# A change to a kernel

A Trainium2 kernel in raw Bass. Each change is traced through the code before it is run; then its result is given, and at the end why.

## The inputs

From the reference program:

~~~python
kernel_name = 'mk_seq_postln_d2_jaxref_r8_d3d2a6'
~~~

The reference program's inputs, by name, type and shape:

~~~text
L0_attn_x: float32 [2, 512, 512]
L0_attn_w_qkv: float32 [512, 768]
L0_attn_w_o: float32 [512, 512]
L0_ffn_bases: int8 [4, 512, 512]
L0_ffn_alphas: float32 [4, 512, 1]
L1_attn_in_proj_w: float32 [18560, 512]
L1_attn_conv_w: float32 [10240, 1, 4]
L1_attn_conv_b: float32 [10240]
L1_attn_dt_bias: float32 [128]
L1_attn_A_log: float32 [128]
L1_attn_D: float32 [128]
L1_attn_norm_w: float32 [8192]
L1_attn_out_w: float32 [512, 8192]
L1_ffn_base_W: float32 [512, 512]
L1_ffn_gate_W: float32 [28, 512]
L1_ffn_lora_A: float32 [28, 8, 512]
L1_ffn_lora_B: float32 [28, 512, 8]
~~~

## The kernel

This version passes the check below. Parts that the changes do not touch are left out, as marked.

~~~python
from contextlib import ExitStack
import numpy as np
import concourse.bass as bass
from concourse import mybir
F32 = mybir.dt.float32
F32R = mybir.dt.float32r
BF16 = mybir.dt.bfloat16
I8 = mybir.dt.int8
U32 = mybir.dt.uint32
ALU = mybir.AluOpType
ACT = mybir.ActivationFunctionType
AX_X = mybir.AxisListType.X
P = 128
SEQS, SEQ, DIM = 2, 512, 512
CHUNKS = SEQS * SEQ // P
CPS = SEQ // P
KT = DIM // P
EPS = 1e-5
HEADS, KV_HEADS, HD = 32, 8, 16
REP = HEADS // KV_HEADS
GROUP_COLS = (REP + 2) * HD
SCALE = HD ** -0.5
MASKED = -1e30
QUANT = 4
SSM_HEADS, HEAD_P, STATE, GROUPS, TAPS = 128, 64, 128, 8, 4
INNER = SSM_HEADS * HEAD_P
UNIT_HEADS = SSM_HEADS // GROUPS // 2
UNIT = UNIT_HEADS * HEAD_P
UT = UNIT // P
GROUP_W = INNER // GROUPS
STEPS = 2 * CHUNKS
SMALL = UT * (TAPS + 1) + UT
EXPERTS, RANK = 28, 8
LORA = EXPERTS * RANK
LORA_SCALE = 16 / RANK
SIDE = EXPERTS + LORA
class Named:
    def __init__(self, nc, ctx):
        self.nc, self.ctx = nc, ctx
    def sb(self, name, shape, dt=F32, side=None):
        return self.ctx.enter_context(self.nc.sbuf_tensor(name, shape, dt, side=side))
    def ps(self, name, shape, dt=F32):
        return self.ctx.enter_context(self.nc.psum_tensor(name, shape, dt))
    def sem(self, name):
        return self.ctx.enter_context(self.nc.semaphore(name))
def wait(eng, sem, value):
    if not (isinstance(value, int) and value <= 0):
        eng.wait_ge(sem, value)
def indexed(ap, g, ahead=0):
    i = g + ahead
    sub = ap[i:i + 1] if isinstance(i, int) else ap[bass.ds(i, 1)]
    return sub if len(sub.shape) == 2 else sub.rearrange("a p n -> (a p) n")
def over(ap, n):
    p, a = ap.shape
    return ap.unsqueeze(2).to_broadcast([p, a, n])
def split_product(pe, dst, left, right, tiles, stop=True):
    for k in range(tiles):
        for n_, (a, b) in enumerate(((0, 0), (0, 1), (1, 0))):
            last = pe.matmul(dst, left[a](k), right[b](k), start=k == 0 and n_ == 0, stop=stop and k == tiles - 1 and n_ == 2)
    return last
def attention(nc, d, keep):
    with ExitStack() as ctx:
        n = Named(nc, ctx)
        attn, ident, wq_t = keep["attn"], keep["ident"], keep["wq_t"]
        ITS = SEQS * KV_HEADS
        PAIRS = REP // 2
        HROWS = 3 * HD
        ROWS = 2 * HROWS
        MAX_AT = ROWS
        STACK = ROWS + 4
        VCOLS = P // REP
        xT = n.sb("xT0", [P, KT, SEQS * SEQ])
        wqkv = n.sb("wqkv", [P, KT, KV_HEADS * GROUP_COLS])
        qkv = n.sb("qkv", [P, ITS, CPS, GROUP_COLS])
        cos = n.sb("cos", [P, CPS, HD // 2])
        sin = n.sb("sin", [P, CPS, HD // 2])
        bases = n.sb("bases", [P, KT, QUANT, DIM], I8)
        alphas = n.sb("alphas", [P, QUANT, DIM])
        wtmp = n.sb("wtmp", [P, DIM])
        ident_b = n.sb("ident_b", [P, P], BF16)
        mask_b = n.sb("mask_b", [P, P], BF16)
        prod = n.sb("rope_prod", [P, 4, CPS, REP + 1, HD // 2])
        one = n.sb("one", [P, 2, HD])
        select = n.sb("head_select", [P, 2])
        select_max = n.sb("max_select", [P, 2])
        q_rot = n.sb("q_rot", [P, CPS, REP, HD])
        k_rot = n.sb("k_rot", [P, CPS, HD])
        qs = n.sb("q_split", [P, 2, CPS, REP, HROWS], F32R)
        ks = n.sb("k_split", [P, 2, CPS, 2, HROWS], F32R)
        vs = n.sb("v_ones", [P, 2, CPS, VCOLS])
        mx = n.sb("max_cols", [P, CPS, PAIRS, 64], F32R)
        qT = n.sb("qT", [P, 2, PAIRS, SEQ], F32R)
# ... lines 93 to 98 stand in the diff
        x0, wo, wo_parts = keep["x0"], keep["acc"][:, 0:KT], keep["wo_parts"]
        pF = n.ps("pF", [P, 4, 512])
        pK = n.ps("pK", [P, 3, 512])
        pO = n.ps("pO", [P, 512])
        in_first, in_second = [n.sem(f"in_first{k}") for k in range(KT)], n.sem("in_second")
        in_tab, in_q = n.sem("in_tab"), n.sem("in_q")
        in_wo, in_x0, wo_high, wo_low = n.sem("in_wo"), n.sem("in_residual"), n.sem("w_o_high_done"), n.sem("w_o_low_done")
        consts, weight = n.sem("consts"), n.sem("weight_steps")
        proj_done, proj_out = n.sem("proj_done"), n.sem("proj_out")
        rope, v_done = n.sem("rope_steps"), n.sem("v_ones_done")
        f_done, f_act, f_dve = n.sem("fill_done"), n.sem("fill_out_act"), n.sem("fill_out_dve")
        max_high, max_done = n.sem("max_high"), n.sem("max_done")
        k_done, exp_done, pv_done = n.sem("key_scores"), n.sem("exp_done"), n.sem("pv_done")
# ... lines 112 to 118 stand in the diff
        BY_DVE = [w for w in BODY if w[0] in ("q", "max")]
        HEADS_K = REP * 3
        assert len(BODY) % 4 == 0 and HEADS_K % 3 == 0
        def bank(what):
            return BODY.index(what) % 4
        def filled(it, what):
            return len(BODY) * (it + 1) + BODY.index(what)
        def out_of(it, what):
            if what[0] == "mx":
                return f_act, 2 * it + 2
            if what[0] == "k":
                return f_act, 2 * it + 3
            return f_dve, (it + 1) * len(BY_DVE) + BY_DVE.index(what) + 1
        def claimed(it, what):
            p = BODY.index(what) - 4
            if p < 0:
                it, p = it - 1, p + len(BODY)
            return out_of(it, BODY[p])
        def bodies(eng, body):
            for par in range(2):
                body(par, par)
            with eng.Fori(1, ITS // 2 - 1) as pair:
                for par in range(2):
                    body(pair * 2 + par, par)
            for par in range(2):
                body(ITS - 2 + par, par)
        def more(it):
            return not (isinstance(it, int) and it == ITS - 1)
        K_UNITS = [[(0, 0)], [(1, 0), (3, 3 * P)], [(2, 0)]]
        BLOCK_AT = {0: 0, 1: 512, 3: 512 + 3 * P, 2: 1024}
        with nc.Block() as block:
            @block.sync
            def _(sp):
                for k in range(KT):
                    sp.dma_start(xT[:, k, 0:SEQ], d["xT"][k * P:(k + 1) * P, 0:SEQ]).then_inc(in_first[k], 16)
                    sp.dma_start(wqkv[:, k], d["wqkv"][k * P:(k + 1) * P, :]).then_inc(in_first[k], 16)
                sp.dma_start(xT[:, :, SEQ:], d["xT"].rearrange("(k p) t -> p k t", p=P)[:, :, SEQ:]).then_inc(in_second, 16)
                sp.dma_start(cos[:], d["cos"]).then_inc(in_tab, 16)
                sp.dma_start(sin[:], d["sin"]).then_inc(in_tab, 16)
                sp.dma_start(bases[:], d["bases"].rearrange("(k p) q o -> p k q o", p=P)).then_inc(in_q, 16)
                sp.dma_start(alphas[:].rearrange("p q o -> p (q o)"),
                             d["alphas"].to_broadcast([P, QUANT * DIM])).then_inc(in_q, 16)
                sp.dma_start(wo, d["w_o"].rearrange("(k p) n -> p k n", p=P)).then_inc(in_wo, 16)
                sp.dma_start(x0[:], d["x"].rearrange("(c p) n -> p c n", p=P)).then_inc(in_x0, 16)
                sp.wait_ge(in_x0, 16)
            @block.tensor
            def _(pe):
                width = KV_HEADS * GROUP_COLS
                for c in range(CHUNKS):
                    if c == CPS:
                        pe.wait_ge(in_second, 16)
                    if c >= 2:
                        pe.wait_ge(proj_out, c - 1)
                    for lo, hi in ((0, 512), (512, width)):
                        for k in range(KT):
                            if c == 0 and lo == 0:
                                pe.wait_ge(in_first[k], 32)
                            last = pe.matmul(pF[:, 2 * (c % 2) + lo // 512, 0:hi - lo], xT[:, k, c * P:(c + 1) * P],
                                             wqkv[:, k, lo:hi], start=k == 0, stop=k == KT - 1)
                    last.then_inc(proj_done, 1)
                pe.wait_ge(proj_out, CHUNKS)
                pe.wait_ge(consts, CONSTS)
                def flip_q(b, par, j):
                    for c in range(CPS):
                        src = qs[:, par, c, 2 * j:2 * j + 2].rearrange("p h n -> p (h n)")
                        last = pe.transpose(pF[0:ROWS, b, c * P:(c + 1) * P], src.bitcast(F32), ident[:])
                    last.then_inc(f_done, 1)
                def flip_k(b, par):
                    for c in range(CPS):
                        src = ks[:, par, c].rearrange("p u n -> p (u n)")
                        last = pe.transpose(pF[0:ROWS, b, c * P:(c + 1) * P], src.bitcast(F32), ident[:])
                    last.then_inc(f_done, 1)
                def flip_max(b):
                    for c in range(CPS):
                        src = mx[:, c].rearrange("p j n -> p (j n)")[:, 0:68]
                        last = pe.transpose(pF[0:68, b, c * P:(c + 1) * P], src.bitcast(F32), ident[:])
                    last.then_inc(f_done, 1)
                def for_maxima(b, par, u):
# ... lines 197 to 206 stand in the diff
                        wait(pe, exp_done, it * HEADS_K + r * 3 + u - 2)
                        for j, at in unit:
                            wide = (CPS - j) * P
                            pe.matmul(pK[:, u, at:at + wide], kT[0:STACK, par, r % 2, j * P:(j + 1) * P],
                                      qT[0:STACK, par, r // 2, j * P:], start=True, stop=False)
                            last = pe.matmul(pK[:, u, at:at + P], mask_b[:], ident_b[:], start=False, stop=True)
                        last.then_inc(k_done, 1)
                def values(it, par):
                    pe.wait_ge(exp_done, it * HEADS_K + HEADS_K)
                    pe.wait_ge(v_done, it + 1)
                    wait(pe, norm_done, it)
                    for j in range(CPS):
                        at = BLOCK_AT[j]
                        for r in range(REP):
                            last = pe.matmul(pO[r * VCOLS:(r + 1) * VCOLS, j * P:], vs[:, par, j],
                                             probsT[:, r, at:at + (CPS - j) * P], start=j == 0, stop=j == CPS - 1)
                    last.then_inc(pv_done, 1)
                def flip_o(it):
                    pe.wait_ge(o_out, it + 1)
                    for c in range(CPS):
                        last = pe.transpose(pO[:, c * P:(c + 1) * P], oT[:, c * P:(c + 1) * P], ident[:])
                    last.then_inc(o_flipped, 1)
                def stacks(it, par, claim):
                    pe.wait_ge(rope, (it + 2) * ROPE)
                    for j in range(PAIRS):
                        flip_q(claim(("q", j)), 1 - par, j)
                    flip_k(claim(("k", 0)), 1 - par)
                def claim_first(what):
                    p = BODY.index(what) - 4
                    if p > 0:
                        pe.wait_ge(*out_of(-1, BODY[p]))
                    return bank(what)
                stacks(-1, 1, claim_first)
                pe.wait_ge(*out_of(-1, ("q", 1)))
                pe.wait_ge(*out_of(-1, ("k", 0)))
                for u in range(len(UNITS)):
                    for_maxima(claim_first(("max", u)), 0, u)
                def body(it, par):
                    ahead = more(it)
                    def claim(what):
                        pe.wait_ge(*claimed(it, what))
                        return bank(what)
                    def maxima(lo, hi):
                        for u in range(lo, hi):
                            for_maxima(claim(("max", u)), 1 - par, u)
                    pe.wait_ge(max_done, it + 1)
                    flip_max(claim(("mx", 0)))
                    if ahead:
                        stacks(it, par, claim)
                    if not (isinstance(it, int) and it == 0):
                        flip_o(it - 1)
                    pe.wait_ge(*out_of(it, ("mx", 0)))
                    key_scores(it, par, 0)
                    if ahead:
                        pe.wait_ge(*out_of(it, ("q", 1)))
                        pe.wait_ge(*out_of(it, ("k", 0)))
                        maxima(0, 4)
                    key_scores(it, par, 1)
                    if ahead:
                        maxima(4, 7)
                    key_scores(it, par, 2)
                    if ahead:
                        maxima(7, 10)
                    key_scores(it, par, 3)
                    if ahead:
                        maxima(10, len(UNITS))
                    values(it, par)
                bodies(pe, body)
                flip_o(ITS - 1)
            @block.scalar
            def _(act):
                for c in range(CHUNKS):
                    act.wait_ge(proj_done, c + 1)
                    src = pF[:, 2 * (c % 2):2 * (c % 2) + 2].rearrange("p a n -> p (a n)")[:, 0:KV_HEADS * GROUP_COLS]
                    act.activation(qkv[:, c // CPS * KV_HEADS:(c // CPS + 1) * KV_HEADS, c % CPS],
                                   src.rearrange("p (g n) -> p g n", g=KV_HEADS), ACT.Copy).then_inc(proj_out, 1)
                act.wait_ge(in_wo, 16)
                for k in range(KT):
                    act.activation(wo_parts[0][:, k], wo[:, k], ACT.Copy).then_inc(wo_high, 1)
                act.wait_ge(consts, CONSTS)
                def masked_keys(it, par):
                    act.wait_ge(f_done, filled(it, ("k", 0)))
                    for v in range(2):
                        m = act.activation(kT[0:ROWS, 1 - par, v], pF[0:ROWS, bank(("k", 0))], ACT.Copy,
                                           scale=select[0:ROWS, v:v + 1])
                    m.then_inc(f_act, 1)
                def empty_o(it):
                    act.wait_ge(pv_done, it + 1)
                    wait(act, o_flipped, it)
                    act.activation(oT[:], pO[:], ACT.Copy).then_inc(o_out, 1)
                masked_keys(-1, 1)
                def body(it, par):
                    act.wait_ge(f_done, filled(it, ("mx", 0)))
                    for j in range(PAIRS):
                        m = act.activation(qT[MAX_AT:STACK, par, j], pF[64 * j:64 * j + 4, bank(("mx", 0))], ACT.Copy)
                    m.then_inc(f_act, 1)
                    if not (isinstance(it, int) and it == 0):
                        empty_o(it - 1)
                    if more(it):
                        masked_keys(it, par)
                    wait(act, pv_done, it)
                    for r in range(REP):
                        for u in range(3):
                            act.wait_ge(k_done, it * HEADS_K + r * 3 + u + 1)
                            wide = 2 * P if u == 2 else 4 * P
                            act.activation(probsT[:, r, u * 512:u * 512 + wide], pK[:, u, 0:wide], ACT.Exp,
                                           scale=SCALE).then_inc(exp_done, 1)
                bodies(act, body)
                empty_o(ITS - 1)
            @block.vector
            def _(dve):
                dve.wait_ge(in_q, 32)
                done = 0
                for k in range(KT):
                    for q in range(QUANT):
                        dst = wq_t[:, k] if q == 0 else wtmp[:]
                        if done:
                            dve.wait_ge(weight, done)
                        dve.tensor_tensor(dst, alphas[:, q], bases[:, k, q], ALU.mult).then_inc(weight, 1)
                        done += 1
                        if q:
                            dve.wait_ge(weight, done)
                            dve.tensor_tensor(wq_t[:, k], wq_t[:, k], wtmp[:], ALU.add).then_inc(weight, 1)
                            done += 1
                for k in range(KT):
                    dve.wait_ge(wo_high, k + 1)
                    dve.tensor_tensor(wo_parts[1][:, k], wo[:, k], wo_parts[0][:, k].bitcast(F32), ALU.subtract).then_inc(wo_low, 1)
                def read_fill(it, what, par):
                    dve.wait_ge(f_done, filled(it, what))
                    kind, i = what
# ... lines 337 to 344 stand in the diff
                    dve.wait_ge(*out_of(it, AHEAD[-1]))
                    at = mx[:, :, :, 0:4].rearrange("p c j (h two) -> p (c j) h two", two=2)
                    src = top[:].rearrange("p c (j h) -> p (c j) h", h=2)
                    high, low = at[:, :, :, 0], at[:, :, :, 1]
                    dve.tensor_scalar(high, src, -1.0, None, ALU.mult).then_inc(max_high, 1)
                    dve.wait_ge(max_high, it + 2)
                    dve.scalar_tensor_tensor(low, src, -1.0, high.bitcast(F32), ALU.mult, ALU.subtract).then_inc(max_done, 1)
                def normalise(it):
                    dve.wait_ge(o_flipped, it + 1)
                    o = pO[:].rearrange("p (a e) -> p a e", e=VCOLS)
                    dve.reciprocal(inv[:], o[:, :, HD]).then_inc(inv_done, 1)
                    dve.wait_ge(inv_done, it + 1)
                    if isinstance(it, int):
                        dst = attn[:, :, it, :]
                    else:
                        dst = attn[:, :, bass.ds(it, 1), :].rearrange("p c a n -> p c (a n)")
                    dve.tensor_tensor(dst.rearrange("p c (r e) -> p c r e", r=REP),
                                      o[:, :, 0:HD].rearrange("p (c r) e -> p c r e", r=REP),
                                      inv[:].rearrange("p (c r) -> p c r", r=REP).unsqueeze(3).to_broadcast([P, CPS, REP, HD]),
                                      ALU.mult).then_inc(norm_done, 1)
                dve.wait_ge(consts, CONSTS)
                for what in BY_DVE:
                    read_fill(-1, what, 0)
                columns(-1)
                def body(it, par):
                    if more(it):
                        for what in BY_DVE[0:PAIRS]:
                            read_fill(it, what, 1 - par)
                    if not (isinstance(it, int) and it == 0):
                        normalise(it - 1)
                    if more(it):
                        for what in BY_DVE[PAIRS:]:
                            read_fill(it, what, 1 - par)
                        columns(it)
                bodies(dve, body)
                normalise(ITS - 1)
            @block.gpsimd
            def _(pool):
                pool.memset(ident[:], 0.0).then_inc(consts, 1)
                pool.memset(mask_b[:], 0.0).then_inc(consts, 1)
                pool.memset(one[:], 1.0).then_inc(consts, 1)
                pool.memset(select[:], 1.0).then_inc(consts, 1)
                pool.memset(select_max[:], 1.0).then_inc(consts, 1)
                pool.memset(mx[:].rearrange("p c j n -> p (c j n)").bitcast(F32), 0.0).then_inc(consts, 1)
                pool.memset(vs[:].rearrange("p a c e -> p (a c e)"), 0.0).then_inc(consts, 1)
                pool.wait_ge(consts, 7)
                pool.affine_select(out=ident[:], in_=ident[:], compare_op=ALU.not_equal, fill=1.0, base=0,
                                   pattern=[[-1, P]], channel_multiplier=1).then_inc(consts, 1)
                pool.affine_select(out=mask_b[:], in_=mask_b[:], compare_op=ALU.is_ge, fill=MASKED, base=0,
                                   pattern=[[-1, P]], channel_multiplier=1).then_inc(consts, 1)
                for sel, first in ((select, HROWS), (select_max, MAX_AT + 2)):
                    pool.affine_select(out=sel[:, 0:1], in_=sel[:, 0:1], compare_op=ALU.is_gt, fill=0.0, base=first,
                                       pattern=[[1, 1]], channel_multiplier=-1).then_inc(consts, 1)
# ... lines 398 to 407 stand in the diff
                        src = qkv[:, it]
                    else:
                        src = qkv[:, bass.ds(it, 1)].rearrange("p a c n -> p (a c) n")
                    heads = src[:, :, 0:(REP + 1) * HD].rearrange("p c (h i two) -> p c h i two", h=REP + 1, two=2)
                    even, odd = heads[:, :, :, :, 0], heads[:, :, :, :, 1]
                    shape = [P, CPS, REP + 1, HD // 2]
                    co = cos[:].unsqueeze(2).to_broadcast(shape)
                    si = sin[:].unsqueeze(2).to_broadcast(shape)
                    base = it * ROPE
                    if isinstance(it, int) and it < 2:
                        pool.wait_ge(proj_out, CPS if it == 0 else CHUNKS)
                    wait(pool, rope, base)
                    for n_, (a, t) in enumerate(((even, co), (odd, si), (even, si), (odd, co))):
                        pool.tensor_tensor(prod[:, n_], a, t, ALU.mult).then_inc(rope, 1)
                    pool.wait_ge(rope, base + 4)
                    for at, (a, b, op) in enumerate(((0, 1, ALU.subtract), (2, 3, ALU.add))):
                        q_out = q_rot[:].rearrange("p c h (i two) -> p c h i two", two=2)[:, :, :, :, at]
                        k_out = k_rot[:].rearrange("p c (i two) -> p c i two", two=2)[:, :, :, at]
                        pool.tensor_tensor(q_out, prod[:, a, :, 0:REP], prod[:, b, :, 0:REP], op).then_inc(rope, 1)
                        pool.tensor_tensor(k_out, prod[:, a, :, REP], prod[:, b, :, REP], op).then_inc(rope, 1)
                    pool.wait_ge(rope, base + 8)
                    if not (isinstance(it, int) and it < 2):
                        pool.wait_ge(f_done, filled(it - 3, ("k", 0)))
                    q_in = q_rot[:].rearrange("p c h e -> p (c h) e")
                    q_parts = qs[:, par].rearrange("p c h n -> p (c h) n")
                    k_parts = ks[:, par].rearrange("p c u n -> p c (u n)").rearrange("p c (a e) -> p c a e", e=HD)
                    q_high, q_low = q_parts[:, :, 0:2 * HD].rearrange("p a (u e) -> p a u e", u=2), q_parts[:, :, 2 * HD:]
                    k_twice = k_rot[:].unsqueeze(2).to_broadcast([P, CPS, 2, HD])
                    pool.tensor_tensor(q_high, q_in.unsqueeze(2).to_broadcast([P, CPS * REP, 2, HD]),
                                       one[:].unsqueeze(1).to_broadcast([P, CPS * REP, 2, HD]), ALU.mult).then_inc(rope, 1)
                    for u in range(2):
                        pool.tensor_tensor(k_parts[:, :, 3 * u:3 * u + 3:2], k_twice,
                                           one[:].unsqueeze(1).to_broadcast([P, CPS, 2, HD]), ALU.mult).then_inc(rope, 1)
                    pool.wait_ge(rope, base + 11)
                    pool.tensor_tensor(q_low, q_in, q_high[:, :, 0].bitcast(F32), ALU.subtract).then_inc(rope, 1)
                    pool.tensor_tensor(k_parts[:, :, 1:6:3], k_twice, k_parts[:, :, 0:6:3].bitcast(F32),
                                       ALU.subtract).then_inc(rope, 1)
                    if not (isinstance(it, int) and it < 2):
                        pool.wait_ge(pv_done, it - 1)
                    pool.tensor_copy(vs[:, par, :, 0:HD], src[:, :, (REP + 1) * HD:]).then_inc(v_done, 1)
                pool.wait_ge(in_tab, 32)
                bodies(pool, rotate)
class Plan:
    def __init__(self):
        self.first = [("x", j, 0) for j in range(UT)] + [("bc", 0, 0), ("bc", 0, 1), ("bc", 1, 0)]
        self.steps = []
        for k in range(STEPS):
            c, half = k % CHUNKS, k // CHUNKS
            ev = [] if half else [("cb", c)]
            ev.append(("x", c % UT, 1 - c // CPS))
            extra = {(0, 0): ("bc", 1, 1), (1, 4): ("bc", 0, 0), (1, 5): ("bc", 0, 1), (1, 6): ("bc", 1, 0)}
            if (half, c) in extra:
                ev.append(extra[half, c])
            self.steps.append(ev)
        flat = [e for ev in self.steps for e in ev]
        self.fills = len(flat)
        self.convs = sum(e[0] != "cb" for e in flat)
    def events(self, g, k, last):
        fill = len(self.first) + self.fills * g + sum(len(e) for e in self.steps[:k])
        conv = len(self.first) + self.convs * g + sum(e[0] != "cb" for ev in self.steps[:k] for e in ev)
        out = []
        for e in self.steps[k]:
            if not (last and k >= CHUNKS + CPS):
                out.append((e, fill, conv))
            fill = fill + 1
            conv = conv + (e[0] != "cb")
        return out
    def emptied(self, g, k, i, sems):
        flat = [(kk, x) for kk, ev in enumerate(self.steps) for x in ev]
        p = sum(len(e) for e in self.steps[:k]) + i - 2
        if p < 0 and isinstance(g, int) and g == 0:
            return sems["taps"], (TAPS - 1) * (len(self.first) + p + 1)
        if p < 0:
            g, p = g - 1, p + len(flat)
        kk, event = flat[p]
        if event[0] == "cb":
            return sems["cb"], g * CHUNKS + event[1] + 1
        return sems["taps"], (TAPS - 1) * self.ready(g, kk, event)
    def parity(self, k, i):
        assert self.fills % 2 == 0
# ... lines 488 to 492 left out
    def ready(self, g, k, event):
# ... lines 494 to 498 left out
        flat = [(kk, x) for kk, ev in enumerate(self.steps) for x in ev if x[0] != "cb"]
        return count + flat.index((k, event)) + 1
PLAN = Plan()
class Front:
# ... lines 503 to 535 left out
    def group_tables(self, sp, tables, last, skips, g, ahead):
        first = (g + ahead) * 2 * UNIT_HEADS
        heads = slice(first, first + 2 * UNIT_HEADS) if isinstance(first, int) else bass.ds(first, 2 * UNIT_HEADS)
        for i in range(2):
            sp.dma_start(self.tab[:, i], tables[:, i, :, heads]).then_inc(self.in_tables, 16)
        sp.dma_start(self.tab[:, 2], last[:, :, heads].to_broadcast([P, CHUNKS, 2 * UNIT_HEADS])).then_inc(self.in_tables, 16)
# ... lines 542 to 546 left out
    def project(self, pe, event, bank, unit, group):
        kind, j, b = event
        w = self.wx if kind == "x" else self.wbc
        if b == 0 and kind == "x":
# ... lines 551 to 556 left out
    def last_tap(self, act, event, fill, index, bank, par, half):
        kind, j, _ = event
        w = self.small[:, half, j * (TAPS + 1):(j + 1) * (TAPS + 1)] if kind == "x" else self.small_bc[:, j]
        act.wait_ge(self.mix_done, fill + 1)
# ... lines 561 to 563 left out
    def activate(self, act, event, index, par):
        kind, j, b = event
        cols = slice(b * SEQ, (b + 1) * SEQ)
        dst = self.X[:, j, cols] if kind == "x" else self.BC[:, j, cols]
        act.wait_ge(self.taps, (TAPS - 1) * (index + 1))
        act.activation(dst, self.conv[:, par], ACT.Silu).then_inc(self.conv_done, 1)
    def run_taps(self, dve, event, index, bank, par, half):
        kind, j, _ = event
        w = self.small[:, half, j * (TAPS + 1):(j + 1) * (TAPS + 1)] if kind == "x" else self.small_bc[:, j]
        dve.wait_ge(self.tap_first, index + 1)
        for back in range(1, TAPS):
            if back > 1:
                dve.wait_ge(self.taps, index * (TAPS - 1) + back - 1)
            m = dve.scalar_tensor_tensor(self.conv[:, par, back:], self.p_mix[:, bank, 0:SEQ - back],
                                         w[:, TAPS - 1 - back:TAPS - back], self.conv[:, par, back:],
                                         ALU.mult, ALU.add)
# ... lines 580 to 594 left out
def layer0_tail(nc, d, keep):
    with ExitStack() as ctx:
# ... lines 597 to 638 left out
        with nc.Block() as block:
# ... lines 640 to 666 left out
            def _(pe):
# ... lines 668 to 707 left out
                for i in range(2 * CHUNKS):
                    c = i % CHUNKS
                    wait(pe, th_out, i - 1)
                    src = (dt if i < CHUNKS else cum)[:, c * P:(c + 1) * P]
                    pe.transpose(pT[:, i % 2, 0:P], src, ident[:]).then_inc(th_done, 1)
                channels(BEFORE_TABLES, len(PLAN.first))
            @block.scalar
            def _(act):
                for i in range(3 * CHUNKS):
# ... lines 717 to 722 left out
                    src = pT[:, i % 2].rearrange("p (k t) -> p k t", k=KT)
# ... lines 724 to 729 left out
                    act.activation(dst, src, ACT.Copy).then_inc(high2, 1)
# ... lines 731 to 760 left out
            def _(dve):
                dve.memset(neg_half[:], -0.5).then_inc(const2, 1)
                dve.memset(ones[:], 1.0).then_inc(const2, 1)
                def residual(i):
# ... lines 765 to 768 left out
                    dve.tensor_tensor(dst[:, c], pM[:, i % 2], res[:, c], ALU.add).then_inc(sum_done, 1)
# ... lines 770 to 774 left out
                    dve.tensor_scalar(ve[:, i:i + 1], mv[:, i, 1:2], EPS, None, ALU.add).then_inc(var_done, 1)
# ... lines 776 to 817 left out
                dve.scalar_tensor_tensor(dt[:], dt[:], 0.0, dabs[:], ALU.max, ALU.add).then_inc(scan, 1)
# ... lines 819 to 822 left out
                for c in range(CHUNKS):
                    cols = slice(c * P, (c + 1) * P)
                    dve.tensor_tensor_scan(cum[:, cols], ones[:], dabs[:, cols], 0.0, ALU.mult, ALU.add).then_inc(scan, 1)
# ... lines 826 to 842 left out
def mixer(nc, d, keep):
    with ExitStack() as ctx:
# ... lines 845 to 914 left out
        with nc.Block() as block:
# ... lines 916 to 952 left out
            def _(pe):
# ... lines 954 to 975 left out
                def group(g, first, last):
                    for k in range(STEPS):
# ... lines 978 to 985 left out
                        if half == 0:
                            e, fill, _ = events[0]
# ... lines 988 to 1004 left out
                        for i, (e, fill, _) in enumerate(PLAN.events(g, k, last)):
# ... lines 1006 to 1031 left out
            def _(act):
# ... lines 1033 to 1056 left out
                def group(g, first, last):
# ... lines 1058 to 1061 left out
                    for k in range(STEPS):
# ... lines 1063 to 1078 left out
                        convs = [(i, e) for i, e in enumerate(PLAN.events(g, k, last)) if e[0][0] != "cb"]
                        for i, (e, fill, index) in convs:
# ... lines 1081 to 1084 left out
                            front.last_tap(act, e, fill, index, PLAN.parity(k, i), PLAN.conv_parity(k, e), target)
                        for i, (e, fill, index) in convs:
# ... lines 1087 to 1097 left out
            def _(dve):
# ... lines 1099 to 1128 left out
                def mean_square(g, k):
# ... lines 1130 to 1132 left out
                    dve.tensor_scalar(mean_sq[:, c, 0:1], ssq[:, 0, c:c + 1], ssq[:, 1, c:c + 1], 1.0 / GROUP_W,
                                      ALU.add, ALU.mult).then_inc(ms_done, 1)
                    dve.wait_ge(ms_done, at_ * 2 + 1)
                    dve.tensor_scalar(mean_sq[:, c, 1:2], mean_sq[:, c, 0:1], EPS, None, ALU.add).then_inc(ms_done, 1)
                def out_sum(g, k):
# ... lines 1138 to 1141 left out
                    dve.scalar_tensor_tensor(acc[:, c], p_out[:], rms[:, c:c + 1], acc[:, c],
                                             ALU.mult, ALU.add).then_inc(out_free, 1)
                    dve.wait_ge(out_free, step(g, k) + 1)
                    dve.scalar_tensor_tensor(acc[:, c], half_out[:, c], rms[:, c:c + 1], acc[:, c],
                                             ALU.mult, ALU.add).then_inc(both_done, 1)
                def group(g, first, last):
# ... lines 1148 to 1151 left out
                    for k in range(STEPS):
# ... lines 1153 to 1173 left out
                        if carries(c):
# ... lines 1175 to 1182 left out
                            dve.tensor_tensor(xskip[:], xskip[:], carried, ALU.add).then_inc(skip_sum, 1)
# ... lines 1184 to 1187 left out
                        for i, (e, fill, index) in enumerate(events):
# ... lines 1189 to 1197 left out
                        if feeds(c):
# ... lines 1199 to 1201 left out
                            if carries(c):
# ... lines 1203 to 1207 left out
                                dve.tensor_tensor(flat, p_state[:], flat, ALU.add).then_inc(state_done, 1)
# ... lines 1209 to 1215 left out
                        dve.tensor_tensor(yk, p_intra[:], xskip[:].rearrange("p h e -> p (h e)"),
                                          ALU.add).then_inc(y_sum, 1)
# ... lines 1218 to 1227 left out
            def _(pool):
                pool.memset(causal[:], 1.0).then_inc(const3, 1)
                pool.wait_ge(const3, 2)
                pool.affine_select(out=causal[:], in_=causal[:], compare_op=ALU.is_ge, fill=0.0, base=0,
                                   pattern=[[1, P]], channel_multiplier=-1).then_inc(const3, 1)
# ... lines 1233 to 1279 left out
def experts(nc, d, keep, out):
    with ExitStack() as ctx:
# ... lines 1282 to 1295 left out
        top = n.sb("top8", [P, 2, 8])
# ... lines 1297 to 1317 left out
        with nc.Block() as block:
            @block.sync
            def _(sp):
                for k in range(KT):
                    sp.dma_start(w[:, k], d["w_experts"][k * P:(k + 1) * P, :]).then_inc(in_w4[k], 16)
                for i, (lo, hi) in enumerate(HALVES):
# ... lines 1324 to 1329 left out
            def _(pool):
                pool.iota(iota[:], pattern=[[1, EXPERTS]], base=0, channel_multiplier=0,
# ... lines 1332 to 1342 left out
            def _(pe):
# ... lines 1344 to 1355 left out
                def base(c):
# ... lines 1357 to 1359 left out
                def expand(c):
                    pe.wait_ge(h_done, c + 1)
                    wait(pe, hflip_out, c)
                    for i, (lo, hi) in enumerate(HALVES):
# ... lines 1364 to 1366 left out
                    for i, (lo, hi) in enumerate(HALVES):
# ... lines 1368 to 1372 left out
                for c in range(CHUNKS + 1):
# ... lines 1374 to 1377 left out
                    if c < CHUNKS:
                        base(c)
# ... lines 1380 to 1382 left out
            def _(act):
# ... lines 1384 to 1394 left out
                def empty_h(c):
                    act.wait_ge(hflip, c + 1)
                    m = None
                    for i, (lo, hi) in enumerate(HALVES):
# ... lines 1399 to 1414 left out
            def _(dve):
                def moments(i, src):
                    dve.bn_stats(stats[:, i % 2], src).then_inc(stats_done, 1)
# ... lines 1418 to 1420 left out
                    dve.tensor_scalar(ve[:, i:i + 1], mv[:, i, 1:2], EPS, None, ALU.add).then_inc(var_done, 1)
# ... lines 1422 to 1440 left out
                def choose(c):
# ... lines 1442 to 1448 left out
                    then(dve.max(top[:, par], logits), 1)
                    then(dve.max_index(top_at[:, par], top[:, par], logits), 2)
                    dve.tensor_copy(p[:, 0:2], top_at[:, par, 0:2]).then_inc(pick_steps, 1)
                    then(dve.tensor_tensor(p[:, 2:3], top[:, par, 1:2], top[:, par, 0:1], ALU.subtract), 4)
# ... lines 1453 to 1455 left out
                    then(dve.tensor_scalar(p[:, 4:5], p[:, 3:4], 1.0, None, ALU.add), 5)
# ... lines 1457 to 1460 left out
                    dve.scalar_tensor_tensor(gates[:, par, 0], gates[:, par, 0], 1.0, gates[:, par, 1],
                                             ALU.mult, ALU.add).then_inc(gate_sum, 1)
# ... lines 1463 to 1467 left out
                def finish(c):
                    dve.wait_ge(base_done, c + 1)
                    dve.tensor_tensor(z[:, c], pB[:, c % 2], x3[:, c], ALU.add).then_inc(z_done, 1)
# ... lines 1471 to 1480 left out
def build(nc, d, out):
    cum_rows = nc.dram_tensor("cum_rows", [GROUPS, 2, CHUNKS, UNIT_HEADS * P], F32, kind="Internal").ap()
    last_row = nc.dram_tensor("last_row", [1, CHUNKS, SSM_HEADS], F32, kind="Internal").ap()
    token_tables = nc.dram_tensor("token_tables", [P, 2, CHUNKS, SSM_HEADS], F32, kind="Internal").ap()
# ... lines 1485 to 1547 left out
def kernel(**inputs):
# ... lines 1549 to 1552 left out
    d = {k[3:]: nc.dram_tensor(k, v.shape, mybir.dt.from_np(v.dtype), kind="ExternalInput").ap() for k, v in arrays.items()}
    out = nc.dram_tensor("out", (SEQS * SEQ, DIM), F32, kind="ExternalOutput").ap()
# ... lines 1555 to 1557 left out
~~~

## The check

Each version is built for the chip and then run in the instruction-level simulator with its race detector on. The run must end, and the outputs must be finite and agree with the reference within bounds. A version can fail by a data race, a semaphore race, a deadlock, NaN or inf, wrong values, a read of memory that it has not written, or a refusal by the build. The simulator fills memory that was never written with NaN and refuses most reads of bytes that still belong to an earlier tile. The race detector takes semaphore waits and drains, with what follows from them, as order. Queue order serves between TensorE's matmuls and transposes, except in the row-tile case below; on another engine it does not order a compute instruction's write after an earlier compute instruction's read, whatever the distance. It also counts as data races, when nothing orders them, two engines on one PSUM bank and 32-partition quadrant, reads included; two matmuls from different row tiles of one tiling mode into one bank and quadrant; and two Pool instructions in which different Q7 cores both read or both write the same 16 partitions, the cores being counted from each operand's start partition. A wait on an engine's compute instruction covers its earlier compute instructions. Most reads of SBUF or PSUM bytes last written under another tensor's name are refused, padding included.

## Change 1, to the kernel above

~~~diff
--- before.py
+++ after.py
@@ -93,6 +93,8 @@
         kT = n.sb("kT", [P, 2, 2, SEQ], F32R)
         WIDE = P * CPS * (CPS + 1) // 2
         probsT = n.sb("probsT", [P, REP, WIDE])
+        row_mask = n.sb("row_mask", [P, CPS * P])
+        tick = n.sb("tick", [P, 1])
         top = n.sb("row_max", [P, CPS, REP])
         inv = n.sb("inv_sum", [P, CPS * REP])
         oT = n.sb("oT", [P, SEQ])
@@ -112,7 +114,7 @@
         o_out, o_flipped = n.sem("o_out"), n.sem("o_flipped")
         inv_done, norm_done = n.sem("inv_done"), n.sem("norm_done")
         ROPE = 13
-        CONSTS = 16
+        CONSTS = 18
         UNITS = [(0, (0, 1)), (0, (2, 3)), (1, (0, 1)), (1, (2, 3))] + [(qc, (r,)) for qc in (2, 3) for r in range(REP)]
         BODY = [("mx", 0), ("q", 0), ("q", 1), ("k", 0)] + [("max", u) for u in range(len(UNITS))]
         AHEAD = BODY[1:]
@@ -197,10 +199,8 @@
                     qc, heads = UNITS[u]
                     wide = (qc + 1) * P
                     for i, r in enumerate(heads):
-                        pe.matmul(pF[:, b, i * wide:(i + 1) * wide], qT[0:ROWS, par, r // 2, qc * P:(qc + 1) * P],
-                                  kT[0:ROWS, par, r % 2, 0:wide], start=True, stop=False)
-                        last = pe.matmul(pF[:, b, (i + 1) * wide - P:(i + 1) * wide], ident_b[:], mask_b[:],
-                                         start=False, stop=True)
+                        last = pe.matmul(pF[:, b, i * wide:(i + 1) * wide], qT[0:ROWS, par, r // 2, qc * P:(qc + 1) * P],
+                                         kT[0:ROWS, par, r % 2, 0:wide], start=True, stop=True)
                     last.then_inc(f_done, 1)
                 def key_scores(it, par, r):
                     for u, unit in enumerate(K_UNITS):
@@ -337,8 +337,14 @@
                     b = bank(what)
                     if kind == "max":
                         qc, heads = UNITS[i]
-                        src = pF[:, b, 0:len(heads) * (qc + 1) * P].rearrange("p (h t) -> p h t", h=len(heads))
-                        dve.tensor_reduce(top[:, qc, heads[0]:heads[-1] + 1], src, AX_X, ALU.max).then_inc(f_dve, 1)
+                        wide = (qc + 1) * P
+                        dve.tensor_copy(tick[:], row_mask[:, 0:1])
+                        for n_, r in enumerate(heads):
+                            m = dve.tensor_tensor_reduce(pF[:, b, n_ * wide:(n_ + 1) * wide],
+                                                         pF[:, b, n_ * wide:(n_ + 1) * wide],
+                                                         row_mask[:, CPS * P - wide:], 1.0, MASKED, ALU.add, ALU.max,
+                                                         top[:, qc, r:r + 1])
+                        m.then_inc(f_dve, 1)
                     else:
                         dve.tensor_copy(qT[0:ROWS, par, i], pF[0:ROWS, b]).then_inc(f_dve, 1)
                 def columns(it):
@@ -398,10 +404,14 @@
                     pool.affine_select(out=sel[:, 1:2], in_=sel[:, 1:2], compare_op=ALU.is_ge, fill=0.0, base=-first,
                                        pattern=[[1, 1]], channel_multiplier=1).then_inc(consts, 1)
                 pool.memset(vs[:, :, :, HD:HD + 1].rearrange("p a c e -> p (a c) e"), 1.0).then_inc(consts, 1)
-                pool.wait_ge(consts, 14)
+                pool.memset(row_mask[:], 0.0).then_inc(consts, 1)
+                pool.wait_ge(consts, 15)
+                pool.affine_select(out=row_mask[:, (CPS - 1) * P:], in_=row_mask[:, (CPS - 1) * P:], compare_op=ALU.is_ge,
+                                   fill=MASKED, base=0, pattern=[[-1, P]], channel_multiplier=1).then_inc(consts, 1)
+                pool.wait_ge(consts, 16)
                 pool.tensor_copy(kT[MAX_AT:P], select_max[MAX_AT:P].unsqueeze(1).unsqueeze(3)
                                  .to_broadcast([P - MAX_AT, 2, 2, SEQ])).then_inc(consts, 1)
-                pool.wait_ge(consts, 15)
+                pool.wait_ge(consts, 17)
                 pool.tensor_copy(ident_b[:], ident[:]).then_inc(consts, 1)
                 def rotate(it, par):
                     if isinstance(it, int):
~~~

### Trace

1. The diff, in order.
 - Hunk 1 adds SBUF `row_mask` [128, 512] fp32 and `tick` [128, 1].
 - Hunk 2 raises `CONSTS` from 16 to 18.
 - Hunk 3 drops the bf16 mask matmul in `for_maxima`, so each head is one matmul with `start=True, stop=True` into its part of bank `b` of `pF`.
 - Hunk 4 replaces `tensor_reduce` with a copy into `tick` and, per head, a `tensor_tensor_reduce` that adds `row_mask`, writes back into `pF` and puts the maximum in `top[:, qc, r:r+1]`. `f_dve` rises on the last one.
 - Hunk 5 builds `row_mask` on Pool and shifts the `consts` waits.

2. Count of `consts`. The seven memsets give 7. The affine selects on `ident` and `mask_b` give 9. The `sel` loop has two selects for each of two tensors, giving 13, and the `vs` ones column gives 14. The new memset gives 15, met by `pool.wait_ge(consts, 15)`. The affine select gives 16, met by the wait for 16. The `kT` copy gives 17, met by the wait for 17, and `ident_b` gives 18. PE, ACT and DVE all wait on `CONSTS` = 18, and every value is reachable. A stale read of `select_max` by the `kT` copy is excluded, since its selects lie at or below 13.

3. Pool cores. The `kT` copy starts at partition 96, while its neighbours start at 0. Could two cores touch one block of 16 partitions unordered? The waits for 16 and 17 stand on both sides of it. The `row_mask` select works in place on partitions from 0, after a wait that covers its memset. The new memset shares no bytes with the `vs` memset before it, and both start at partition 0. Nothing is open there.

4. Mask values. The select keeps 0 where partition - column >= 0 and fills -1e30 elsewhere, on columns 384..511. For `qc=0`, `wide` = 128 and the slice is `row_mask[:, 384:]`, only the triangle. For `qc=2`, `wide` = 384 and the slice starts at 128: 256 zero columns, then the triangle. For `qc=3` it is the whole tensor. The removed product of `ident_b` and `mask_b` added the same triangle to the last 128 columns. Hence the maxima are the same, with seed -1e30 below any real score.

5. PSUM bits after hunk 3. For u=0, head 0 writes columns 0..127 with `start=True`, then head 1 writes 128..255 with `start=True`. The second clears head 0's bits but no data, and no later matmul accumulates on head 0. The largest unit is two heads of 256 columns, or one of 512, exactly one bank. Both matmuls use rows 0..95, so the row tile does not differ between them. `mask_b` and `ident_b` remain in use in `key_scores`.

6. Operands of the new reduce. in0 is PSUM, in1 is SBUF: only one tensor input in PSUM, as the Trainium skill's PSUM page requires of VectorE. The output in PSUM is fp32, so the narrow-write rule is kept. Output and in0 are the same range, element for element. in1 has the same [128, wide] shape, and the accumulator output is [128, 1]. The argument order reads as scale 1.0, seed, op0 add, op1 max, accumulator. The Trainium skill does not give this builder's signature, so some risk stays.

7. Bank ordering. DVE now also writes the bank. `dve.wait_ge(f_done, filled(it, what))` comes before it, and that increment sits on the last matmul of the unit, covering the earlier one. The next PE write to the bank is four fills later, behind `pe.wait_ge(*claimed(it, what))`, which for a "max" names an `f_dve` value. The increment is on `m`, the last head's reduce, and a wait on it covers the first head's reduce too. `f_dve` still rises once per fill: `BY_DVE` has 2 + 12 = 14 entries, so `(it + 1) * 14 + index + 1` holds for it = -1 (1..14), for it = 0 (15..28) and at the end. `BODY` is 16 long, so bank numbers repeat correctly. Of the fills, ACT reads only the "mx" and "k" ones, under the same claims.

8. `top`. `columns` waits on `out_of(it, AHEAD[-1])`, the last reduce, before reading all of `top`. Does the next trip's write wait for that read? `scalar_tensor_tensor` raises `max_done`. PE takes `pe.wait_ge(max_done, it + 1)` before `flip_max`, and its later max fills raise `f_done`, on which the new reduce waits. That write after read is ordered. The units cover all heads for qc 0..3, so every column is written.

9. `row_mask` and `tick` reads. DVE passes `dve.wait_ge(consts, CONSTS)` before the first `read_fill`, and Pool wrote all 512 columns. `row_mask` is never written again. `tick` is written and never read, so no write after read exists.

10. Is `tick` written twice with nothing between? For u and u+1 the chain through `f_done` only reaches back to the drain of u-3 for the later one, so no semaphore orders adjacent copies. The pair is a write after a write on one strict-FIFO engine, with at least one full reduce between (tick, reduce, tick, reduce for one-head units). The hazard stated as unordered at any distance is a write after a read. The skill's VectorE page gives the same-engine hazard as a stale read directly after a write, one intervening op removing it. Both copies also store the same zeros. This leans towards acceptance, though it is the least supported point.

11. Space. The additions are 2052 bytes per partition. The `keep` tensors' declarations are left out, so no total can be formed.

12. Weighing. Counts, mask alignment, bank claims and `top` all close. Remaining risks are the unfenced repeated write of `tick`, then the builder's view of `tensor_tensor_reduce` with a PSUM output. The riskiest new access is the in-place DVE write to `pF`, closed by `pe.wait_ge(*claimed(it, what))` against `m.then_inc(f_dve, 1)`. The forecast is that the version passes.

Verdict before the run: it passes the check (chance of passing: 66 in 100).

### Result

The version failed with a data race.

~~~text
RaceCondition: Single-core race (core 0)
WRITE(tick) without proper synchronization with prior op WRITE(tick) which is DVE instruction #35, but this WRITE is only synchronized with DVE instructions through #34.
Prior Instruction I-1383 : DVE TensorCopy wait:S[fill_done]>=4 out=[dt.float32@tick_set:[[1, 128], [1, 1]]] in=[dt.float32@row_mask_set:[[512, 128], [1, 1]]] 
Current Instruction I-1387 : DVE TensorCopy wait:S[fill_done]>=5 out=[dt.float32@tick_set:[[1, 128], [1, 1]]] in=[dt.float32@row_mask_set:[[512, 128], [1, 1]]] 
~~~

## Why change 1 failed

Another version passed the same check. Against the failing version:

~~~diff
--- before.py
+++ after.py
@@ -94,7 +94,6 @@
         WIDE = P * CPS * (CPS + 1) // 2
         probsT = n.sb("probsT", [P, REP, WIDE])
         row_mask = n.sb("row_mask", [P, CPS * P])
-        tick = n.sb("tick", [P, 1])
         top = n.sb("row_max", [P, CPS, REP])
         inv = n.sb("inv_sum", [P, CPS * REP])
         oT = n.sb("oT", [P, SEQ])
@@ -109,6 +108,7 @@
         proj_done, proj_out = n.sem("proj_done"), n.sem("proj_out")
         rope, v_done = n.sem("rope_steps"), n.sem("v_ones_done")
         f_done, f_act, f_dve = n.sem("fill_done"), n.sem("fill_out_act"), n.sem("fill_out_dve")
+        fill_seen = n.sem("fill_seen")
         max_high, max_done = n.sem("max_high"), n.sem("max_done")
         k_done, exp_done, pv_done = n.sem("key_scores"), n.sem("exp_done"), n.sem("pv_done")
         o_out, o_flipped = n.sem("o_out"), n.sem("o_flipped")
@@ -334,11 +334,12 @@
                 def read_fill(it, what, par):
                     dve.wait_ge(f_done, filled(it, what))
                     kind, i = what
+                    if kind == "max":
+                        dve.sem_inc(fill_seen, 1)
                     b = bank(what)
                     if kind == "max":
                         qc, heads = UNITS[i]
                         wide = (qc + 1) * P
-                        dve.tensor_copy(tick[:], row_mask[:, 0:1])
                         for n_, r in enumerate(heads):
                             m = dve.tensor_tensor_reduce(pF[:, b, n_ * wide:(n_ + 1) * wide],
                                                          pF[:, b, n_ * wide:(n_ + 1) * wide],
~~~

In `read_fill`, every "max" fill begins with `dve.tensor_copy(tick[:], row_mask[:, 0:1])`, always into the same [128, 1] buffer. The message names the copies behind `fill_done` >= 4 and >= 5. By `filled(-1, what)` these are ("max", 0) and ("max", 1).

DVE instructions before them are 28 weight steps, 4 `wo_low` subtractions and the two "q" copies. The first `tick` copy is therefore #35.

The second copy waits for the fill of ("max", 1). Before issuing it, PE had waited on `f_dve` only up to 2, through `out_of(-1, ("q", 1))`, and that is DVE #34. The claim for ("max", 1) asks only for ("q", 0), value 1. No wait reaches #35, which matches "only synchronized with DVE instructions through #34".

The deciding rule comes from the check, confirmed by the message: between compute instructions, semaphore waits and drains, with what follows from them, make order, and queue order serves only between TensorE's matmuls and transposes, except in the row-tile case. Two writes to one address on DVE therefore need a wait or an explicit drain between them.

The repair removes the copy and the buffer. It puts `dve.sem_inc(fill_seen, 1)` in its place, which writes no memory. That cures the race rather than hiding it.

Only the checker objects. Both copies store the zeros of `row_mask` column 0, and nothing reads `tick`, so either order leaves the same bytes. A chip run was not run.

The trace in hindsight. Step 10 went wrong, and it stood at the right place. It found that "no semaphore orders adjacent copies", then let the pair through on three grounds.

The first was that only a write after a read is named as unordered "at any distance". That clause only names one case. The check counts semaphore waits and drains as order, and among compute instructions grants queue order only between TensorE's matmuls and transposes, except in the row-tile case.

The second was the VectorE measurement in which one intervening op removes a stale read. That describes silicon and a read after a write, not what the detector accepts.

The third, equal zeros, bears on harm in a chip, not on a check of accesses.

The printed code was enough: ("max", 1) has BODY position 5, so `claim_first` waits for position 1, ("q", 0). The strongest earlier wait is for ("q", 1), which precedes the first `tick` copy.

Step 12 then listed this as a remaining risk and still named the PSUM write as the riskiest. The counts in steps 2, 7 and 11 hold on recount.

To carry over. When a change adds a scratch write on VectorE that repeats on one buffer, find a semaphore wait or an explicit drain that covers the previous write, even if nothing reads the buffer and the values are equal. Under this check, queue order and intervening DVE instructions do not supply that order.
